# A change to a kernel

A Trainium2 kernel in Tile for eight cores. Each change is traced through the code before it is run; then its result is given, and at the end why.

## The inputs

From the reference program:

~~~python
kernel_name = 'mk_macaron_d1_jaxref_r8_b293f8'
~~~

The reference program's inputs, by name, type and shape, before any split over the cores:

~~~text
L0_attn_x: bfloat16 [2, 2048, 128]
L0_attn_rope_cos: bfloat16 [508, 4]
L0_attn_rope_sin: bfloat16 [508, 4]
L0_attn_wq: bfloat16 [128, 128]
L0_attn_wk: bfloat16 [128, 128]
L0_attn_wv: bfloat16 [128, 128]
L0_attn_wo: bfloat16 [128, 128]
L0_attn_q_norm_w: bfloat16 [8]
L0_attn_k_norm_w: bfloat16 [8]
L0_ffn_gate_w: bfloat16 [8, 128]
L0_ffn_w_gate: bfloat16 [8, 128, 176]
L0_ffn_w_up: bfloat16 [8, 128, 176]
L0_ffn_w_down: bfloat16 [8, 176, 128]
L0_ffn_sw_gate: bfloat16 [128, 176]
L0_ffn_sw_up: bfloat16 [128, 176]
L0_ffn_sw_down: bfloat16 [176, 128]
L0_ffn_shared_gate_w: bfloat16 [1, 128]
~~~

## The kernel

This version passes the check below. Parts that the changes do not touch are left out, as marked.

~~~python
import math
import numpy as np
import ml_dtypes
import concourse.tile as tile
import concourse.bass as bass
from concourse import mybir
A = mybir.ActivationFunctionType
O = mybir.AluOpType
AX = mybir.AxisListType
BF = mybir.dt.bfloat16
F16 = mybir.dt.float16
F32 = mybir.dt.float32
I32 = mybir.dt.int32
GROUPS = [list(range(8))]
NCH = 13
SHIFT = 50.0
BG = 1.8
def input_shard_spec():
    return {}
def _selector():
    s = np.zeros((9, NCH * 128), np.float32)
    for i in range(1584):
        s[i // 176, i] = 1.0
    return s.astype(ml_dtypes.bfloat16)
def _rope_pad():
    t = np.zeros((64, 8), np.float32)
    t[:, 0:4] = 1.0
    return t.astype(ml_dtypes.bfloat16)
class Kern:
    def __init__(self, tc, ins, outs, cp, wp, pp):
        self.tc, self.nc, self.ins, self.out = tc, tc.nc, ins, outs[0]
        self.cp, self.wp, self.pp = cp, wp, pp
    def ps(self, tag, shape, dt, name):
        return self.pp.tile(shape, dt, name=name, tag=tag, bufs=3 if tag == "S" else 1)
    def identity(self):
        nc, cp = self.nc, self.cp
        ones = self.ones = cp.tile([128, 128], F32, name="ones")
        nc.gpsimd.memset(ones[:], 1.0)
        self.mhalf = cp.tile([128, 64], F32, name="mhalf")
        nc.gpsimd.memset(self.mhalf[:], -0.5)
        warm = cp.tile([128, 1], F32, name="warm")
        nc.scalar.activation(warm[:], ones[:, 0:1], A.Silu)
        self.id32 = cp.tile([128, 128], F32, name="id32")
        nc.gpsimd.affine_select(out=self.id32[:], in_=ones[:], compare_op=O.is_equal, fill=0.0, base=0,
                                pattern=[[-1, 128]], channel_multiplier=1)
        self.id16 = cp.tile([128, 128], F16, name="id16")
        nc.gpsimd.tensor_copy(self.id16[:], self.id32[:])
        self.idb = cp.tile([128, 128], BF, name="idb")
        nc.gpsimd.tensor_copy(self.idb[:], self.id32[:])
    def consts(self):
        nc, cp, ins = self.nc, self.cp, self.ins
        with self.tc.high_priority():
            self.identity()
        self.x0 = []
        warm = self.pewarm = cp.tile([128, 512], BF, name="pe_warm")
        nc.vector.memset(warm[:], 0.0)
        pw = self.ps("S", [128, 2, 512], F32, "pe_warm_out")
        for _ in range(20):
            nc.tensor.matmul(pw[:, 0, :], warm[:, 0:128], warm[:], start=True, stop=True)
        pid = nc.sync.partition_id()
        for h in range(2):
            xb = cp.tile([128, 2, 128], BF, name=f"xb{h}")
            x = ins["L0_attn_x"]
            nc.sync.dma_start(out=xb[0:64, 0, :], in_=x[h, bass.ds(pid * 64, 64), :])
            nc.sync.dma_start(out=xb[64:128, 0, :], in_=x[h, bass.ds(pid * 64 + 1536, 64), :])
            nc.sync.dma_start(out=xb[:, 1, :], in_=x[h, bass.ds(pid * 128 + 512, 128), :])
            self.x0.append(xb)
        gw = self.gw = cp.tile([9, 128], BF, name="gw")
        nc.scalar.dma_start(out=gw[0:8, :], in_=ins["L0_ffn_gate_w"][:, :])
        nc.scalar.dma_start(out=gw[8:9, :], in_=ins["L0_ffn_shared_gate_w"][:, :])
        self.wg = cp.tile([128, NCH * 128], BF, name="wg")
        self.wu = cp.tile([128, NCH * 128], BF, name="wu")
        for w, a, b in ((self.wg, "L0_ffn_w_gate", "L0_ffn_sw_gate"), (self.wu, "L0_ffn_w_up", "L0_ffn_sw_up")):
            eng = nc.scalar if w is self.wg else nc.sync
            eng.dma_start(out=w[:, 0:1408].rearrange("p (e i) -> p e i", e=8), in_=ins[a].rearrange("e h i -> h e i"))
            eng.dma_start(out=w[:, 1408:1584], in_=ins[b][:, :])
        self.sel = cp.tile([128, NCH * 128], BF, name="sel")
# ... lines 78 to 80 left out
        self.wd = cp.tile([128, NCH, 128], BF, name="wd")
        nc.sync.dma_start(out=self.wd[:, 0:11, :], in_=ins["L0_ffn_w_down"].rearrange("e i h -> (e i) h").rearrange("(c p) h -> p c h", p=128))
        nc.scalar.dma_start(out=self.wd[:, 11, :], in_=ins["L0_ffn_sw_down"][0:128, :])
        nc.scalar.dma_start(out=self.wd[0:48, 12, :], in_=ins["L0_ffn_sw_down"][128:176, :])
        wraw = self.wraw = cp.tile([128, 4, 128], BF, name="wraw")
        for i, n in enumerate(("wq", "wk", "wv", "wo")):
            (nc.sync if i % 2 else nc.scalar).dma_start(out=wraw[:, i, :], in_=ins["L0_attn_" + n][:, :])
        nw = cp.tile([128, 2, 8], BF, name="nw")
        for i, n in enumerate(("q_norm_w", "k_norm_w")):
            nc.gpsimd.dma_start(out=nw[:, i, :], in_=ins["L0_attn_" + n][:].unsqueeze(0).broadcast_to([128, 8]))
        dram = self.nc.dram_tensor("rope_tab", [512, 8], BF)
        padt = self.nc.inline_tensor(_rope_pad(), name="rope_pad")
# ... lines 93 to 96 left out
        rb = cp.tile([128, 8], BF, name="rb")
        nc.gpsimd.dma_start(out=rb[0:64, :], in_=padt[:, :])
        nc.gpsimd.dma_start(out=rb[64:128, :], in_=dram[bass.ds(pidg * 64, 64), :])
        self.cos = cp.tile([128, 8], F32, name="cos")
        self.sin = cp.tile([128, 8], F32, name="sin")
        c4 = self.cos[:].rearrange("p (d two) -> p d two", two=2)
        s4 = self.sin[:].rearrange("p (d two) -> p d two", two=2)
        for i in range(2):
            nc.gpsimd.tensor_copy(c4[:, :, i], rb[:, 0:4])
        nc.gpsimd.tensor_scalar(s4[:, :, 0], rb[:, 4:8], -1.0, None, op0=O.mult)
        nc.gpsimd.tensor_copy(s4[:, :, 1], rb[:, 4:8])
        self.wqk = cp.tile([128, 2, 16, 8], F32, name="wqk")
        nc.gpsimd.tensor_scalar(self.wqk[:, 0], nw[:, 0:1, :].broadcast_to([128, 16, 8]), 1.0 / math.sqrt(8.0), None, op0=O.mult)
        nc.gpsimd.tensor_copy(self.wqk[:, 1], nw[:, 1:2, :].broadcast_to([128, 16, 8]))
        self.wcos = cp.tile([128, 2, 16, 8], F32, name="wcos")
        self.wsin = cp.tile([128, 2, 16, 8], F32, name="wsin")
# ... lines 113 to 116 left out
        self.qtok, self.ktok, self.vown, self.kall, self.vall, self.kown = [], [], [], [], [], []
        for h in range(2):
            q = cp.tile([128, 2, 4, 4, 32], F16, name=f"qtok{h}")
            k = cp.tile([128, 2, 2, 4, 32], F16, name=f"ktok{h}")
            v = cp.tile([128, 2, 16, 9], F16, name=f"vown{h}")
# ... lines 122 to 128 left out
            self.kown.append(cp.tile([128, 2, 256], F16, name=f"kown{h}"))
            self.kall.append(cp.tile([128, 8, 2, 256], F16, name=f"kall{h}"))
            self.vall.append(cp.tile([128, 8, 2 * 16 * 9], F16, name=f"vall{h}"))
        self.cTs = [cp.tile([128, 256], F16, name=f"cT{i}") for i in range(2)]
        self.qz = [cp.tile([128, 4, 256], F16, name=f"qz{i}") for i in range(2)]
# ... lines 134 to 136 left out
        self.hold = self.tail = False
        self.gwT = None
    def prep_gate(self):
        nc, cp, gw = self.nc, self.cp, self.gw
        pt = self.ps("pv", [128, 9], BF, "pt_gw")
        nc.tensor.transpose(pt[:], gw[:], self.idb[0:9, 0:9])
        self.gwT = cp.tile([128, 9], BF, name="gwT")
        nc.vector.tensor_copy(self.gwT[:, 0:8], pt[:, 0:8])
        nc.vector.tensor_scalar(self.gwT[:, 8:9], pt[:, 8:9], 0.5, None, op0=O.mult)
    def prep_weights(self):
        nc, cp, wraw = self.nc, self.cp, self.wraw
        pw = self.ps("pv", [128, 4, 128], BF, "pt_w")
        for i in range(4):
            nc.tensor.transpose(pw[:, i, :], wraw[:, i, :], self.idb[:])
        self.wqkvo = cp.tile([128, 512], BF, name="wqkvo")
        nc.vector.tensor_copy(self.wqkvo[:], pw[:].rearrange("p a b -> p (a b)"))
    def rsqrt(self, x, scale, eps, n, pre, power=False, pool=True):
        nc, wp = self.nc, self.wp
        v = wp.tile([128, n], F32, name=pre + "_rv", tag=f"rs_v{n}", bufs=2)
        nc.vector.tensor_scalar(v[:], x, scale, eps, op0=O.mult, op1=O.add)
        y = wp.tile([128, n], F32, name=pre + "_rs", tag=f"rs_y{n}", bufs=2)
        if power:
            nc.gpsimd.tensor_tensor(y[:], v[:], self.mhalf[:, 0:n], op=O.pow)
            return y
        sh = wp.tile([128, n], I32, name=pre + "_sh", tag=f"rs_sh{n}", bufs=2)
        nc.vector.tensor_scalar(sh[:], v[:].bitcast(I32), 1, None, op0=O.logical_shift_right)
        nc.vector.tensor_scalar(y[:].bitcast(I32), sh[:], -1.0, float(0x5F3759DF), op0=O.mult, op1=O.add)
        t = wp.tile([128, n], F32, name=pre + "_t", tag=f"rs_t{n}", bufs=2)
        if n > 2 and pool:
            g = nc.gpsimd
            for _ in range(2):
                g.tensor_tensor(t[:], y[:], y[:], op=O.mult)
                g.tensor_tensor(t[:], t[:], v[:], op=O.mult)
                g.tensor_scalar(t[:], t[:], -0.5, 1.5, op0=O.mult, op1=O.add)
                g.tensor_tensor(y[:], y[:], t[:], op=O.mult)
            return y
        for _ in range(2):
            nc.vector.tensor_tensor(t[:], y[:], y[:], op=O.mult)
            nc.vector.scalar_tensor_tensor(t[:], v[:], -0.5, t[:], op0=O.mult, op1=O.mult)
            nc.vector.scalar_tensor_tensor(y[:], t[:], 1.5, y[:], op0=O.add, op1=O.mult)
        return y
    def ln_steps(self, x, pre, split, res):
        nc, wp = self.nc, self.wp
        g = nc.gpsimd
        st = wp.tile([128, 2, 6], F32, name=pre + "_st", tag="ln_st", bufs=2)
        mv = wp.tile([128, 2, 2], F32, name=pre + "_mv", tag="ln_mv", bufs=2)
# ... lines 183 to 187 left out
        rs = self.rsqrt(mv[:, :, 1], 1.0, 1e-5, 2, pre, True)
        yield 1.0
        hi = wp.tile([128, 2, 128], F16, name=pre + "_hi", tag="ln_hi", bufs=2)
# ... lines 191 to 196 left out
        xn = wp.tile([128, 2, 128], F32, name=pre + "_xn", tag="ln_xn", bufs=2)
# ... lines 198 to 201 left out
        lo = wp.tile([128, 2, 128], F16, name=pre + "_lo", tag="ln_lo", bufs=2)
# ... lines 203 to 205 left out
    def gating(self, lg, pre, bg, tag="m"):
        nc, wp = self.nc, self.wp
        e = nc.gpsimd if bg else nc.vector
        t8 = wp.tile([128, 2, 8], F32, name=pre + "_t8", tag="f_t8", bufs=2)
        for j in range(2):
            nc.vector.max(t8[:, j, :], lg[:, j, 0:8])
        yield 0.4
        nb = wp.tile([128, 2], F32, name=pre + "_nb", tag="f_nb", bufs=2)
        e.tensor_tensor(nb[:], t8[:, :, 0], t8[:, :, 1], op=O.add)
        e.tensor_scalar(nb[:], nb[:], -0.5, None, op0=O.mult)
        e.memset(t8[:, :, 2:8], 3.0e38)
        yield 0.7 * bg
        rp = wp.tile([128, 2, 8], F32, name=pre + "_rp", tag="f_rp", bufs=2)
        for j in range(2):
            nc.vector.match_replace(rp[:, j, :], t8[:, j, :], lg[:, j, 0:8], -3.0e38)
        mk = wp.tile([128, 2, 9], F32, name=pre + "_mk", tag="f_mk", bufs=2)
        e.memset(mk[:], 1.0)
        nc.vector.tensor_tensor(mk[:, :, 0:8], rp[:], lg[:, :, 0:8], op=O.not_equal)
        th = wp.tile([128, 2, 9], F32, name=pre + "_th", tag="f_th", bufs=2)
        for j in range(2):
            nc.scalar.activation(th[:, j, 0:8], lg[:, j, 0:8], A.Tanh, bias=nb[:, j:j + 1], scale=1.0)
        nc.scalar.activation(th[:, :, 8], lg[:, :, 8], A.Tanh)
        yield 2.0 * bg
        yield 2.0 * bg
        c = wp.tile([128, 2, 9], F16, name=pre + "_c", tag="f_c", bufs=2)
        nc.vector.scalar_tensor_tensor(c[:], th[:], 1.0, mk[:], op0=O.add, op1=O.mult)
        yield 0.5
        pc = self.ps(tag, [9, 256], F16, pre + "_pc")
        for j in range(2):
            nc.tensor.transpose(pc[:, j * 128:(j + 1) * 128], c[:, j, :], self.id16[:])
        self.cT = self.cTs[self.nc_ % 2]
        self.nc_ += 1
        nc.vector.tensor_copy(self.cT[0:9, :], pc[:])
        yield 0.5
    def spread(self, cT, pre):
        nc = self.nc
        d = nc.dram_tensor(pre + "_cd", [9, 256], F16)
        nc.sync.dma_start(out=d[:, :], in_=cT[0:9, :])
        cb = self.cp.tile([128, NCH, 256], F16, name=pre + "_cb")
        for e in range(9):
            a, end = 176 * e, 176 * e + 176
            while a < end:
                n = min(end, (a // 128 + 1) * 128) - a
                nc.sync.dma_start(out=cb[a % 128:a % 128 + n, a // 128, :], in_=d[e:e + 1, :].broadcast_to([n, 256]))
                a += n
        return cb
    def ffn_bg(self, x, y, pre):
        bg = True
        nc, wp = self.nc, self.wp
        res = []
        yield from self.ln_steps(x, pre, True, res)
        hi, lo = res[0]
        pt = self.ps("m", [128, 4, 128], F16, pre + "_pt")
        for j in range(2):
            nc.tensor.transpose(pt[:, j, :], hi[:, j, :], self.id16[:])
        xT = wp.tile([128, 4, 128], F16, name=pre + "_xT", tag="f_xT", bufs=2)
# ... lines 262 to 266 left out
        pl = self.ps("m", [128, 2, 16], F32, pre + "_pl")
# ... lines 268 to 270 left out
        lg = wp.tile([128, 2, 9], F32, name=pre + "_lg", tag="f_lg", bufs=2)
# ... lines 272 to 274 left out
        cT = self.cT
        hh = wp.tile([128, NCH, 256], F16, name=pre + "_h", tag="f_h", bufs=2)
        cb = self.spread(cT, pre)
        for c0 in range(0, NCH, 2):
            n = min(2, NCH - c0)
            rows = 128 if n == 2 else 48
            def mm(w, rhs, name):
                if self.tail:
                    p = self.ps("S", [128, 2, 512], F32, f"{pre}_{name}{c0}")[:, 0, :]
                    for i in range(n):
                        cc = c0 + i
                        nc.tensor.matmul(p[0:rows, i * 256:(i + 1) * 256], w[:, cc * 128:cc * 128 + rows], rhs, start=True, stop=True)
                    return p[0:rows, 0:n * 256]
                p = self.ps("m", [128, 512], F32, f"{pre}_{name}{c0}")
                for i in (*range(n), 0):
                    cc = c0 + i
                    nc.tensor.matmul(p[0:rows, i * 256:(i + 1) * 256], w[:, cc * 128:cc * 128 + rows], rhs, start=True, stop=True)
                return p[0:rows, 0:n * 256]
            def tl(name):
                return wp.tile([128, 512], F16, name=f"{pre}_{name}{c0}", tag="f_" + name, bufs=2)[0:rows, 0:n * 256]
            hv = hh[0:rows, c0:c0 + n, :].rearrange("p a b -> p (a b)")
            sg = tl("sgb")
            G = mm(self.wg, xhT, "g")
            if self.tail:
                nc.scalar.activation(sg, G, A.Silu)
                yield 0
                U = mm(self.wu, xhT, "u")
                nc.vector.tensor_tensor(hv, U, sg, op=O.mult)
                yield 0
                continue
            th = tl("th")
            nc.scalar.activation(th, G, A.Tanh, scale=0.5)
            nc.vector.scalar_tensor_tensor(sg, th, 1.0, G, op0=O.add, op1=O.mult)
            yield 1.6
            U = mm(self.wu, xhT, "u")
            nc.vector.scalar_tensor_tensor(hv, U, 0.5, sg, op0=O.mult, op1=O.mult)
            yield 1.5
        for c0 in range(0, NCH, 4):
            m = min(4, NCH - c0)
            rows = 128 if m == 4 else 48
            hv = hh[0:rows, c0:c0 + m, :]
            nc.vector.tensor_tensor(hv, hv, cb[0:rows, c0:c0 + m, :], op=O.mult)
            yield 0.3
        po = self.ps("pv" if self.tail else "m", [128, 2, 128], F32, pre + "_po")
        self.hold = True
        for j in range(2):
            for cc in range(NCH):
                rows = 128 if cc < 12 else 48
                nc.tensor.matmul(po[:, j, :], hh[0:rows, cc, j * 128:(j + 1) * 128], self.wd[0:rows, cc, :], start=(cc == 0), stop=(cc == NCH - 1))
                if cc in (4, 9) or (cc == NCH - 1 and not j):
                    yield 0.5 * bg
        nc.vector.scalar_tensor_tensor(y, po[:], 0.25, x[:], op0=O.mult, op1=O.add)
        self.hold = False
        yield 0.4
    def ffn_fg(self, x, y, pre, power=True, tag="m"):
        nc, wp, V = self.nc, self.wp, self.nc.vector
        st = wp.tile([128, 2, 6], F32, name=pre + "_st", tag="ln_st", bufs=2)
        mv = wp.tile([128, 2, 2], F32, name=pre + "_mv", tag="ln_mv", bufs=2)
        for j in range(2):
            V.bn_stats(st[:, j, :], x[:, j, :])
        for j in range(2):
            V.bn_aggr(mv[:, j, :], st[:, j, :])
        rs = self.rsqrt(mv[:, :, 1], 1.0, 1e-5, 2, pre, power)
        yield
        hi = wp.tile([128, 2, 128], F16, name=pre + "_hi", tag="ln_hi", bufs=2)
        for j in range(2):
            V.tensor_scalar(hi[:, j, :], x[:, j, :], mv[:, j, 0:1], rs[:, j:j + 1], op0=O.subtract, op1=O.mult)
        yield
        pt = self.ps(tag, [128, 4, 128], F16, pre + "_pt")
        xT = wp.tile([128, 4, 128], F16, name=pre + "_xT", tag="f_xT", bufs=2)
        for j in range(2):
            nc.tensor.transpose(pt[:, j, :], hi[:, j, :], self.id16[:])
        V.tensor_copy(xT[:, 0:2], pt[:, 0:2])
        xhT = xT[:, 0:2, :].rearrange("p a b -> p (a b)")
        hh = wp.tile([128, NCH, 256], F16, name=pre + "_h", tag="f_h", bufs=2)
        G, S, C = {}, {}, {}
        def span(p):
            n = 2 if p < 6 else 1
            return 2 * p, n, 128 if n == 2 else 48
        def issue(p):
            c0, n, rows = span(p)
            gu = G[p] = self.ps("S", [128, 2, 512], F32, f"{pre}_gu{p}")
            for a, w in ((0, self.wg), (1, self.wu)):
                for i in range(n):
                    cc = c0 + i
                    nc.tensor.matmul(gu[0:rows, a, i * 256:(i + 1) * 256], w[:, cc * 128:cc * 128 + rows], xhT, start=True, stop=True)
            S[p] = wp.tile([128, 512], F16, name=f"{pre}_sg{p}", tag="f_sg", bufs=4)
            nc.scalar.activation(S[p][0:rows, 0:n * 256], gu[0:rows, 0, 0:n * 256], A.Silu)
        def mult(p):
            c0, n, rows = span(p)
            hv = hh[0:rows, c0:c0 + n, :].rearrange("p a b -> p (a b)")
            V.tensor_tensor(hv, G[p][0:rows, 1, 0:n * 256], S[p][0:rows, 0:n * 256], op=O.mult)
        def spread(c0):
            m = min(4, NCH - c0)
            rows = 128 if m == 4 else 48
            cs = wp.tile([128, 4, 256], F16, name=f"{pre}_cs{c0}", tag="f_cs", bufs=2)
            CB = self.ps("S", [128, 2, 512], F32, f"{pre}_cb{c0}")
            cv = CB[:].rearrange("p a b -> p (a b)")
            for i in range(m):
                cc = c0 + i
                nc.tensor.matmul(cv[0:rows, i * 256:(i + 1) * 256], self.sel[:, cc * 128:cc * 128 + rows], self.cT[:], start=True, stop=True)
            C[c0] = cs[0:rows, 0:m].rearrange("p a b -> p (a b)")
            nc.scalar.copy(C[c0], cv[0:rows, 0:m * 256])
        def weigh(c0):
            m = min(4, NCH - c0)
            rows = 128 if m == 4 else 48
            hv = hh[0:rows, c0:c0 + m, :].rearrange("p a b -> p (a b)")
            V.tensor_tensor(hv, hv, C[c0], op=O.mult)
        def down(c0):
            for j in range(2):
                for cc in range(c0, min(c0 + 4, NCH)):
                    rows = 128 if cc < 12 else 48
                    nc.tensor.matmul(po[j][:, 0:128], hh[0:rows, cc, j * 128:(j + 1) * 128], self.wd[0:rows, cc, :], start=(cc == 0), stop=(cc == NCH - 1))
        yield
        issue(0)
        yield
        issue(1)
        yield
        if self.gwT is None:
            self.prep_gate()
        xn = wp.tile([128, 2, 128], F32, name=pre + "_xn", tag="ln_xn", bufs=2)
        for j in range(2):
            V.tensor_scalar(xn[:, j, :], x[:, j, :], mv[:, j, 0:1], rs[:, j:j + 1], op0=O.subtract, op1=O.mult)
        lo = wp.tile([128, 2, 128], F16, name=pre + "_lo", tag="ln_lo", bufs=2)
        V.tensor_tensor(lo[:], xn[:], hi[:], op=O.subtract)
        yield
        for j in range(2):
            nc.tensor.transpose(pt[:, 2 + j, :], lo[:, j, :], self.id16[:])
        V.tensor_copy(xT[:, 2:4], pt[:, 2:4])
        pl = self.ps(tag, [128, 2, 16], F32, pre + "_pl")
        for j in range(2):
            nc.tensor.matmul(pl[:, j, 0:9], xT[:, j, :], self.gwT[:], start=True, stop=False)
            nc.tensor.matmul(pl[:, j, 0:9], xT[:, 2 + j, :], self.gwT[:], start=False, stop=True)
        yield
        lg = wp.tile([128, 2, 9], F32, name=pre + "_lg", tag="f_lg", bufs=2)
        V.tensor_copy(lg[:], pl[:, :, 0:9])
        g = self.gating(lg, pre, False, tag)
        next(g)
        mult(0)
        issue(2)
        yield
        next(g)
        next(g)
        mult(1)
        issue(3)
        yield
        next(g)
        next(g)
        run(g)
        yield
        mult(2)
        spread(0)
        yield
        mult(3)
        weigh(0)
        issue(4)
        po = [self.ps(t, [128, 512], F32, f"{pre}_po{t}") for t in ("m", "pv")]
        yield
        spread(4)
        down(0)
        mult(4)
        weigh(4)
        yield
        issue(5)
        down(4)
        yield
        issue(6)
        spread(8)
        mult(5)
        weigh(8)
        yield
        spread(12)
        mult(6)
        down(8)
        weigh(12)
        yield
        down(12)
        for j in range(2):
            V.scalar_tensor_tensor(y[:, j], po[j][:, 0:128], 0.25, x[:, j, :], op0=O.mult, op1=O.add)
        yield
    def qkv(self, x, h, bg):
        nc, wp, e = self.nc, self.wp, self.nc.vector
        pre = f"a{h}"
        if bg:
            res = []
            yield from self.ln_steps(x, pre, False, res)
            hi = res[0][0]
        else:
            st = wp.tile([128, 2, 6], F32, name=pre + "_st", tag="ln_st", bufs=2)
            mv = wp.tile([128, 2, 2], F32, name=pre + "_mv", tag="ln_mv", bufs=2)
            for j in range(2):
                e.bn_stats(st[:, j, :], x[:, j, :])
            for j in range(2):
                e.bn_aggr(mv[:, j, :], st[:, j, :])
            rs = self.rsqrt(mv[:, :, 1], 1.0, 1e-5, 2, pre, True)
            yield
            hi = wp.tile([128, 2, 128], F16, name=pre + "_hi", tag="ln_hi", bufs=2)
            for j in range(2):
                e.tensor_scalar(hi[:, j, :], x[:, j, :], mv[:, j, 0:1], rs[:, j:j + 1], op0=O.subtract, op1=O.mult)
        pt = self.ps("m", [128, 2, 128], F16, pre + "_pt")
        for j in range(2):
            nc.tensor.transpose(pt[:, j, :], hi[:, j, :], self.id16[:])
        xT = wp.tile([128, 2, 128], F16, name=pre + "_xT", tag="a_xT", bufs=2)
        nc.vector.tensor_copy(xT[:], pt[:])
        yield 0.7
        raw = wp.tile([128, 2, 384], F32, name=pre + "_raw", tag="a_raw", bufs=1)
        sq = wp.tile([128, 2, 256], F32, name=pre + "_sq", tag="a_sq", bufs=1)
        if bg:
            for j in range(2):
                p = self.ps("m", [128, 512], F32, f"{pre}_qkv{j}")
                nc.tensor.matmul(p[:, 0:384], xT[:, j, :], self.wqkvo[:, 0:384], start=True, stop=True)
                nc.vector.tensor_copy(raw[:, j], p[:, 0:384])
                yield 1.2
            nc.gpsimd.tensor_copy(self.vown[h][:, :, :, 0:8], raw[:, :, 256:384].rearrange("p j (h d) -> p j h d", d=8))
            nc.vector.tensor_tensor(sq[:], raw[:, :, 0:256], raw[:, :, 0:256], op=O.mult)
            yield 0.6
        else:
            ps = [self.ps("m", [128, 512], F32, pre + "_qkv0"), self.ps("pv", [128, 512], F32, pre + "_qkv1")]
            for j in range(2):
                nc.tensor.matmul(ps[j][:, 0:384], xT[:, j, :], self.wqkvo[:, 0:384], start=True, stop=True)
            for j in range(2):
                nc.scalar.activation(sq[:, j, 128:256], ps[j][:, 128:256], A.Square)
            for j in range(2):
                nc.scalar.copy(raw[:, j, 0:256], ps[j][:, 0:256])
            for j in range(2):
                nc.scalar.copy(self.vown[h][:, j, :, 0:8], ps[j][:, 256:384].rearrange("p (h d) -> p h d", d=8))
            nc.scalar.activation(sq[:, :, 0:128], raw[:, :, 0:128], A.Square)
            yield
        v5 = "p (t g s) d -> p t g (s d)"
        def stat(a):
            p = f"{pre}{a}"
            ss = wp.tile([128, 2, 16], F32, name=p + "_ss", tag="a_ss", bufs=2)
            nc.vector.tensor_reduce(ss[:], sq[:, :, 128 * a:128 * a + 128].rearrange("p j (h d) -> p j h d", d=8), axis=AX.X, op=O.add)
            return self.rsqrt(ss[:].rearrange("p j h -> p (j h)"), 0.125, 1e-6, 32, p, False, bg)
        if bg:
            rsd = {a: stat(a) for a in (1, 0)}
            for _ in range(3):
                yield 1.6
        for a in (1, 0):
            p = f"{pre}{a}"
            if not bg:
                rs = stat(a)
                yield
            else:
                rs = rsd[a]
            qn = wp.tile([128, 32, 8], F32, name=p + "_qn", tag="a_qn", bufs=2)
            src = raw[:, :, 128 * a:128 * a + 128].rearrange("p j (h d) -> p j h d", d=8)
            e.tensor_tensor(qn[:].rearrange("p (j h) d -> p j h d", j=2), src, rs[:].rearrange("p (j h) -> p j h", j=2).unsqueeze(3).broadcast_to([128, 2, 16, 8]), op=O.mult)
            t1 = wp.tile([128, 16, 8], F32, name=p + "_t1", tag="a_t1", bufs=2)
            t2 = wp.tile([128, 16, 8], F32, name=p + "_t2", tag="a_t2", bufs=2)
            e.tensor_tensor(t1[:], qn[:, 0:16], self.wcos[:, a], op=O.mult)
            for i in range(2):
                e.tensor_tensor(t2[:, :, i::2], qn[:, 0:16, 1 - i::2], self.wsin[:, a, :, i::2], op=O.mult)
            t1v, t2v = t1[:].rearrange(v5, t=2, g=4), t2[:].rearrange(v5, t=2, g=4)
            if a:
                e.tensor_tensor(self.ktok[h][:, 0, :, :, 0:16], t1v, t2v, op=O.add)
                e.tensor_tensor(self.ktok[h][:, 1, :, :, 0:16], qn[:, 16:32].rearrange(v5, t=2, g=4), self.wqk[:, 1].rearrange(v5, t=2, g=4), op=O.mult)
                pk = self.ps("m", [128, 2, 256], F16, pre + "_pk")
                for t in range(2):
                    for j in range(2):
                        nc.tensor.transpose(pk[:, t, j * 128:(j + 1) * 128], self.ktok[h][:, j, t].rearrange("p g c -> p (g c)"), self.id16[:])
                nc.vector.tensor_copy(self.kown[h][:], pk[:])
                self.exchange(h)
            else:
                w = self.wqk[:, 0].rearrange(v5, t=2, g=4)
                q1 = qn[:, 16:32].rearrange(v5, t=2, g=4)
                for hg in range(4):
                    t, s = divmod(hg, 2)
                    sl = slice(8 * s, 8 * s + 8)
                    e.tensor_tensor(self.qtok[h][:, 0, hg, :, sl], t1v[:, t, :, sl], t2v[:, t, :, sl], op=O.add)
                    nc.gpsimd.tensor_tensor(self.qtok[h][:, 1, hg, :, sl], q1[:, t, :, sl], w[:, t, :, sl], op=O.mult)
            yield 1.2
        yield 1.6
    def qT(self, h, hg, name, pool, tag):
        nc = self.nc
        pq = self.ps("m", [128, 256], F16, f"{name}_pq")
        for j in range(2):
            nc.tensor.transpose(pq[:, j * 128:(j + 1) * 128], self.qtok[h][:, j, hg].rearrange("p g c -> p (g c)"), self.id16[:])
        t = pool.tile([128, 256], F16, name=name, tag=tag, bufs=8)
        nc.vector.tensor_copy(t[:], pq[:])
        return t
    def exchange(self, h):
        with self.tc.collective(replica_groups=GROUPS, shared_outs=[self.kall[h][:], self.vall[h][:]], sems=2) as cc:
            sk, sv = cc.sems
            n = cc.remote_dma_broadcast_einops(self.kall[h][:].rearrange("p r t k -> p r (t k)"), self.kown[h][:].rearrange("p t k -> p (t k)"), remote_sem=sk, repeat="R p f -> S p R f")
            m = cc.remote_dma_broadcast_einops(self.vall[h][:], self.vown[h][:].rearrange("p j h d -> p (j h d)"), remote_sem=sv, repeat="R p f -> S p R f")
            cc.wait_inc(sk, n, acquire=[self.kall[h][:]])
            cc.wait_inc(sv, m, acquire=[self.vall[h][:]])
    def max_hg(self, h, hg):
        nc = self.nc
        t = hg // 2
        mx = self.wp.tile([128, 2, 4], F32, name=f"mx{h}{hg}", tag="mx", bufs=3)
        q0 = self.qT(h, hg, f"q0{h}{hg}", self.wp, "q0")
        qz = self.qz[self.nz % 2]
        self.nz += 1
        for g in range(4):
            sl = slice(32 * g, 32 * g + 32)
            nc.gpsimd.tensor_copy(qz[sl, g, :], q0[sl, :])
        yield 0.8
        first = not (h or hg)
        if first:
            for p in range(2):
                pm = self.ps("S", [128, 2, 512], F32, f"pm{h}{hg}{p}")
                for i in range(2):
                    nc.tensor.matmul(pm[:, i, :], qz[:, 2 * p + i, 0:128], self.kall[h][:, :, t, 64:128], start=True, stop=True)
                nc.vector.tensor_reduce(mx[:, 0, 2 * p:2 * p + 2], pm[:], axis=AX.X, op=O.max)
        for g in range(0 if first else 4):
            pm = self.ps("m", [128, 8, 64], F32, f"pm{h}{hg}{g}")
            for n in (4, 8):
                nc.tensor.matmul(pm[:, 0:n], qz[:, g, 0:128], self.kall[h][:, 0:n, t, 64:128], start=True, stop=True)
            nc.vector.reduce_max(mx[:, 0, g:g + 1], pm[:].rearrange("p a b -> p (a b)"), axis=AX.X)
            yield 1.5
        if first:
            pm = self.ps("S", [128, 2, 512], F32, f"pn{h}{hg}")[:, 0, 0:256].rearrange("p (a b) -> p a b", a=4)
        else:
            pm = self.ps("m", [128, 4, 64], F32, f"pn{h}{hg}")
        for g in range(4):
            nc.tensor.matmul(pm[:, g, :], qz[:, g, 128:256], self.kall[h][:, 0, t, 64:128], start=True, stop=True)
        nc.vector.tensor_reduce(mx[:, 1, :], pm[:], axis=AX.X, op=O.max)
        yield 0.9
        nc.vector.tensor_scalar(self.qtok[h][:, :, hg, :, 16], mx[:], -1.0, -SHIFT, op0=O.mult, op1=O.add)
        yield 0.3
        self.qt[h, hg] = self.qT(h, hg, f"qT{h}{hg}", self.wp, "qT")
        yield 0.35
    def finish_hg(self, h, hg):
        nc, wp = self.nc, self.wp
        t, s = divmod(hg, 2)
        ot = wp.tile([128, 256], F32, name=f"ot{h}{hg}", tag="t_ot", bufs=2)
        nc.vector.tensor_copy(ot[:], self.pv[:])
        yield 0.35
        pot = self.ps("m", [128, 2, 4, 32], F32, f"pot{h}{hg}")
        for j in range(2):
            nc.tensor.transpose(pot[:, j].rearrange("p g c -> p (g c)"), ot[:, j * 128:(j + 1) * 128], self.id32[:])
        rl = self.rl[:, h, hg]
        nc.vector.reciprocal(rl, pot[:, :, :, 8])
        nc.vector.tensor_tensor(self.at[h][:, :, t, :, s, :], pot[:, :, :, 0:8], rl.unsqueeze(3).broadcast_to([128, 2, 4, 8]), op=O.mult)
        yield 0.5
    def project(self, h):
        nc, wp = self.nc, self.wp
        pa = self.ps("m", [128, 2, 128], F16, f"pa{h}")
        for j in range(2):
            nc.tensor.transpose(pa[:, j, :], self.at[h][:, j].rearrange("p t g s d -> p (t g s d)"), self.id16[:])
        aT = wp.tile([128, 2, 128], F16, name=f"aT{h}", tag="t_aT", bufs=2)
        nc.vector.tensor_copy(aT[:], pa[:])
        yield 0.4
        pw = self.ps("m", [128, 2, 128], F32, f"pw{h}")
        for j in range(2):
            nc.tensor.matmul(pw[:, j, :], aT[:, j, :], self.wqkvo[:, 384:512], start=True, stop=True)
        nc.vector.tensor_tensor(self.x2[h][:], pw[:], self.x1[h][:], op=O.add)
        yield 0.4
    def scores(self, h, hg, r):
        nc = self.nc
        t = hg // 2
        qT = self.qt[h, hg]
        S = [self.ps("S", [128, 2, 512], F32, f"S{h}{hg}{r}{sp}") for sp in range(2)]
        for j in range(2):
            for g in range(4):
                nc.tensor.matmul(S[g // 2][:, g % 2, j * 256:(j + 1) * 256], self.kall[h][32 * g:32 * g + 32, r, t, j * 128:(j + 1) * 128],
                                 qT[32 * g:32 * g + 32, :], start=True, stop=True, tile_position=(32 * g, 0))
        return S
    def exps(self, h, hg, r, S):
        P = []
        for sp in range(2):
            p = self.wp.tile([128, 2, 512], BF, name=f"P{h}{hg}{r}{sp}", tag="P", bufs=6)
            self.nc.scalar.activation(p[:], S[sp][:], A.Exp)
            P.append(p)
        return P
    def values(self, h, hg, r, P):
        t, s = divmod(hg, 2)
        v = self.vall[h][:, r, :].rearrange("p (j h d) -> p j h d", j=2, d=9)
        for j in range(2):
            for g in range(4):
                self.nc.tensor.matmul(self.pv[32 * g:32 * g + 9, :], v[:, j, 8 * t + 2 * g + s, :], P[g // 2][:, g % 2, j * 256:(j + 1) * 256],
                                      start=(r == 0 and j == 0), stop=(r == 7 and j == 1), tile_position=(0, 32 * g))
    def attention(self, bg):
        seq = [(h, hg, r) for h in range(2) for hg in range(4) for r in range(8)]
        S = self.scores(*seq[0])
        prev, left = None, 0.0
        for i, (h, hg, r) in enumerate(seq):
            left = min(left + BG, BG)
            P = self.exps(h, hg, r, S)
            if i + 1 < len(seq):
                n = seq[i + 1]
                while (n[0], n[1]) not in self.qt:
                    next(bg)
                S = self.scores(*n)
            fin = prev is not None and prev[2] == 7
            if left > 0 and not fin:
                left -= next(bg, 9.0)
            if prev is not None:
                self.values(*prev)
                if fin:
                    while self.hold:
                        next(bg)
                    run(self.finish_hg(prev[0], prev[1]))
                    self.finished.add(prev[0:2])
                    left = 0.0
            prev = (h, hg, r, P)
            while left >= 0.6:
                left -= next(bg, 9.0)
        self.values(*prev)
        while self.hold:
            next(bg)
        run(self.finish_hg(1, 3))
    def attention_exact(self, h):
        nc, wp = self.nc, self.wp
        for hg in range(4):
            nc.vector.memset(self.qtok[h][:, :, hg, :, 16], 0.0)
            q0 = self.qT(h, hg, f"qX{h}{hg}", wp, "q0")
            em = wp.tile([128, 2, 2, 4], F32, name=f"em{h}{hg}", tag="em", bufs=2)
# ... lines 685 to 687 left out
                        pm = self.ps("S", [128, 2, 512], F32, f"em{h}{hg}{g}{j}{p}")
# ... lines 689 to 700 left out
    def check(self):
        nc, cp = self.nc, self.cp
        rl = self.rl[:].rearrange("p a b c d -> p (a b c d)")
        ok = cp.tile([128, 64], F32, name="ok")
        nc.vector.tensor_scalar(ok[:], rl, 1.0e-36, None, op0=O.is_ge)
        nc.vector.scalar_tensor_tensor(ok[:], rl, 1.0e25, ok[:], op0=O.is_le, op1=O.mult)
        cnt = cp.tile([128, 1], F32, name="okc")
        nc.vector.reduce_sum(cnt[:], ok[:], axis=AX.X)
        pc = self.ps("m", [1, 1], F32, "okp")
        nc.tensor.matmul(pc[:], cnt[:], self.ones[:, 0:1], start=True, stop=True)
        bad = cp.tile([1, 1], I32, name="bad")
        nc.vector.tensor_scalar(bad[:], pc[:], -1.0, 8192.0, op0=O.mult, op1=O.add)
        return nc.values_load(bad[0:1, 0:1], min_val=0, max_val=8192)
    def chain(self, *gens):
        for g in gens:
            yield from g
    def output(self):
        nc = self.nc
        ya = self.cp.tile([128, 8, 512], BF, name="yall")
        with self.tc.collective(replica_groups=GROUPS, shared_outs=[ya[:]], sems=1) as cc:
            (s,) = cc.sems
            n = cc.remote_dma_broadcast_einops(ya[:], self.y[:].rearrange("p h j c -> p (h j c)"), remote_sem=s, repeat="R p f -> S p R f")
            cc.wait_inc(s, n, acquire=[ya[:]])
        yv = ya[:].rearrange("p r (h j c) -> p r h j c", h=2, j=2)
        for h in range(2):
# ... lines 726 to 728 left out
            nc.gpsimd.dma_start(out=o[1536:2048].rearrange("(r p) c -> p r c", p=64), in_=yv[64:128, :, h, 0, :])
def run(g):
    for _ in g:
        pass
def kernel(tc, ins, outs):
    with tc.sbuf_pool(name="cp", bufs=1) as cp, tc.sbuf_pool(name="wp", bufs=2) as wp, tc.psum_pool(name="pp", bufs=1) as pp:
        k = Kern(tc, ins, outs, cp, wp, pp)
        k.qt, k.nz, k.finished = {}, 0, set()
        k.at = [cp.tile([128, 2, 2, 4, 2, 8], F16, name=f"at{h}") for h in range(2)]
        k.x1 = [cp.tile([128, 2, 128], F32, name=f"x1{h}") for h in range(2)]
        k.x2 = [cp.tile([128, 2, 128], F32, name=f"x2{h}") for h in range(2)]
        k.y = cp.tile([128, 2, 2, 128], BF, name="yb")
        k.rl = cp.tile([128, 2, 4, 2, 4], F32, name="rl")
        k.consts()
        E = mybir.EngineType
        def work():
            for hg in (1, 2, 3):
                yield from k.max_hg(0, hg)
            yield from k.qkv(k.x1[1], 1, True)
            for hg in range(4):
                yield from k.max_hg(1, hg)
            while (0, 3) not in k.finished:
                yield 9.0
            yield from k.project(0)
            yield from k.ffn_bg(k.x2[0], k.y[:, 0], "f20")
        def adv(g, n=1):
            for _ in range(n):
                next(g, None)
        nc = tc.nc
        bg = work()
        with tc.manual_schedule(engines={E.PE, E.Activation, E.DVE}):
            run(k.ffn_fg(k.x0[0], k.x1[0], "f10", False))
            qa = k.qkv(k.x1[0], 0, False)
            fb = k.ffn_fg(k.x0[1], k.x1[1], "f11", True, "S")
            adv(qa)
            k.prep_weights()
            adv(fb)
            adv(qa)
            adv(fb)
            adv(qa)
            adv(fb, 3)
            adv(qa)
            adv(qa)
            adv(fb, 2)
            run(qa)
            gm = k.max_hg(0, 0)
            adv(gm)
            adv(fb, 4)
            run(gm)
            run(fb)
            ex = wp.tile([128, 1], F32, name="exp_set")
            nc.scalar.activation(ex[:], k.x1[1][:, 0, 0:1], A.Exp, scale=0.0)
            k.pv = k.ps("pv", [128, 256], F32, "pv")
            nc.vector.memset(k.pv[:], 0.0)
            k.attention(bg)
            k.tail = True
            run(k.project(1))
            ft = k.ffn_fg(k.x2[1], k.y[:, 1], "f21")
            adv(ft)
            adv(bg, 2)
            adv(ft)
            adv(bg, 2)
            adv(ft)
            for _ in range(6):
                adv(ft)
                adv(bg, 2)
            run(bg)
            bad = k.check()
            run(ft)
        with tc.If(bad != 0):
            for h in range(2):
                k.pv = k.ps("pv", [128, 256], F32, f"pvx{h}")
                nc.vector.memset(k.pv[:], 0.0)
                k.attention_exact(h)
                run(k.project(h))
                run(k.ffn_fg(k.x2[h], k.y[:, h], f"g2{h}"))
        k.output()
~~~

## The check

Each version is built for the chip and then run in the instruction-level simulator with its race detector on. The run must end, and the outputs must be finite and agree with the reference within bounds. A version can fail by a data race, a semaphore race, a deadlock, NaN or inf, wrong values, a read of memory that it has not written, or a refusal by the build. The simulator fills memory that was never written with NaN and refuses most reads of bytes that still belong to an earlier tile. Tile gives a tile its slot at its first write; tiles of one tag take their slots in the order in which the code first writes them, while other ready work may be reordered; a deadlock over slots is found when the kernel is built.

## Change 1, to the kernel above

~~~diff
--- before.py
+++ after.py
@@ -55,7 +55,7 @@
         warm = self.pewarm = cp.tile([128, 512], BF, name="pe_warm")
         nc.vector.memset(warm[:], 0.0)
         pw = self.ps("S", [128, 2, 512], F32, "pe_warm_out")
-        for _ in range(20):
+        for _ in range(16):
             nc.tensor.matmul(pw[:, 0, :], warm[:, 0:128], warm[:], start=True, stop=True)
         pid = nc.sync.partition_id()
         for h in range(2):
@@ -326,7 +326,7 @@
         nc.vector.scalar_tensor_tensor(y, po[:], 0.25, x[:], op0=O.mult, op1=O.add)
         self.hold = False
         yield 0.4
-    def ffn_fg(self, x, y, pre, power=True, tag="m"):
+    def ffn_fg(self, x, y, pre, power=True, late=False):
         nc, wp, V = self.nc, self.wp, self.nc.vector
         st = wp.tile([128, 2, 6], F32, name=pre + "_st", tag="ln_st", bufs=2)
         mv = wp.tile([128, 2, 2], F32, name=pre + "_mv", tag="ln_mv", bufs=2)
@@ -336,11 +336,13 @@
             V.bn_aggr(mv[:, j, :], st[:, j, :])
         rs = self.rsqrt(mv[:, :, 1], 1.0, 1e-5, 2, pre, power)
         yield
+        if self.gwT is None:
+            self.prep_gate()
         hi = wp.tile([128, 2, 128], F16, name=pre + "_hi", tag="ln_hi", bufs=2)
         for j in range(2):
             V.tensor_scalar(hi[:, j, :], x[:, j, :], mv[:, j, 0:1], rs[:, j:j + 1], op0=O.subtract, op1=O.mult)
         yield
-        pt = self.ps(tag, [128, 4, 128], F16, pre + "_pt")
+        pt = self.ps("S" if late else "m", [128, 4, 128], F16, pre + "_pt")
         xT = wp.tile([128, 4, 128], F16, name=pre + "_xT", tag="f_xT", bufs=2)
         for j in range(2):
             nc.tensor.transpose(pt[:, j, :], hi[:, j, :], self.id16[:])
@@ -385,66 +387,100 @@
                 for cc in range(c0, min(c0 + 4, NCH)):
                     rows = 128 if cc < 12 else 48
                     nc.tensor.matmul(po[j][:, 0:128], hh[0:rows, cc, j * 128:(j + 1) * 128], self.wd[0:rows, cc, :], start=(cc == 0), stop=(cc == NCH - 1))
+        def low():
+            xn = wp.tile([128, 2, 128], F32, name=pre + "_xn", tag="ln_xn", bufs=2)
+            for j in range(2):
+                V.tensor_scalar(xn[:, j, :], x[:, j, :], mv[:, j, 0:1], rs[:, j:j + 1], op0=O.subtract, op1=O.mult)
+            lo = wp.tile([128, 2, 128], F16, name=pre + "_lo", tag="ln_lo", bufs=2)
+            V.tensor_tensor(lo[:], xn[:], hi[:], op=O.subtract)
+            return lo
+        def logits(lo, pt):
+            for j in range(2):
+                nc.tensor.transpose(pt[:, 2 + j, :], lo[:, j, :], self.id16[:])
+            V.tensor_copy(xT[:, 2:4], pt[:, 2:4])
+            pl = self.ps("m", [128, 2, 16], F32, pre + "_pl")
+            for j in range(2):
+                nc.tensor.matmul(pl[:, j, 0:9], xT[:, j, :], self.gwT[:], start=True, stop=False)
+                nc.tensor.matmul(pl[:, j, 0:9], xT[:, 2 + j, :], self.gwT[:], start=False, stop=True)
+            lg = wp.tile([128, 2, 9], F32, name=pre + "_lg", tag="f_lg", bufs=2)
+            return lg, pl
+        def rest():
+            lo = low()
+            yield 1.2
+            lg, pl = logits(lo, self.ps("m", [128, 4, 128], F16, pre + "_pt2"))
+            yield 0.7
+            V.tensor_copy(lg[:], pl[:, :, 0:9])
+            yield 0.3
+            yield from self.gating(lg, pre, True)
+            cb = self.spread(self.cT, pre)
+            for _ in range(4):
+                yield 1.6
+            for c0 in range(0, NCH, 4):
+                m = min(4, NCH - c0)
+                rows = 128 if m == 4 else 48
+                hv = hh[0:rows, c0:c0 + m, :]
+                V.tensor_tensor(hv, hv, cb[0:rows, c0:c0 + m, :], op=O.mult)
+                yield 0.4
+            po = self.ps("m", [128, 2, 128], F32, pre + "_po")
+            self.hold = True
+            for j in range(2):
+                for cc in range(NCH):
+                    rows = 128 if cc < 12 else 48
+                    nc.tensor.matmul(po[:, j, :], hh[0:rows, cc, j * 128:(j + 1) * 128], self.wd[0:rows, cc, :], start=(cc == 0), stop=(cc == NCH - 1))
+                    if cc in (4, 9) or (cc == NCH - 1 and not j):
+                        yield 0.5
+            V.scalar_tensor_tensor(y[:], po[:], 0.25, x[:], op0=O.mult, op1=O.add)
+            self.hold = False
+            yield 0.4
         yield
-        issue(0)
+        if late:
+            self.rest = rest
+            for p in range(3):
+                issue(p)
+                yield
+            for p in range(7):
+                mult(p)
+                if p < 4:
+                    issue(p + 3)
+                yield
+            return
+        for p in range(3):
+            issue(p)
+        lo = low()
+        mult(0)
+        lg, pl = logits(lo, pt)
+        mult(1)
+        issue(3)
+        V.tensor_copy(lg[:], pl[:, :, 0:9])
         yield
-        issue(1)
-        yield
-        if self.gwT is None:
-            self.prep_gate()
-        xn = wp.tile([128, 2, 128], F32, name=pre + "_xn", tag="ln_xn", bufs=2)
-        for j in range(2):
-            V.tensor_scalar(xn[:, j, :], x[:, j, :], mv[:, j, 0:1], rs[:, j:j + 1], op0=O.subtract, op1=O.mult)
-        lo = wp.tile([128, 2, 128], F16, name=pre + "_lo", tag="ln_lo", bufs=2)
-        V.tensor_tensor(lo[:], xn[:], hi[:], op=O.subtract)
-        yield
-        for j in range(2):
-            nc.tensor.transpose(pt[:, 2 + j, :], lo[:, j, :], self.id16[:])
-        V.tensor_copy(xT[:, 2:4], pt[:, 2:4])
-        pl = self.ps(tag, [128, 2, 16], F32, pre + "_pl")
-        for j in range(2):
-            nc.tensor.matmul(pl[:, j, 0:9], xT[:, j, :], self.gwT[:], start=True, stop=False)
-            nc.tensor.matmul(pl[:, j, 0:9], xT[:, 2 + j, :], self.gwT[:], start=False, stop=True)
-        yield
-        lg = wp.tile([128, 2, 9], F32, name=pre + "_lg", tag="f_lg", bufs=2)
-        V.tensor_copy(lg[:], pl[:, :, 0:9])
-        g = self.gating(lg, pre, False, tag)
+        g = self.gating(lg, pre, False)
         next(g)
-        mult(0)
-        issue(2)
-        yield
+        mult(2)
+        issue(4)
         next(g)
         next(g)
-        mult(1)
-        issue(3)
+        mult(3)
+        issue(5)
+        next(g)
         yield
-        next(g)
+        mult(4)
         next(g)
         run(g)
+        spread(0)
+        mult(5)
+        issue(6)
         yield
-        mult(2)
-        spread(0)
-        yield
-        mult(3)
+        po = [self.ps(t, [128, 512], F32, f"{pre}_po{t}") for t in ("m", "pv")]
         weigh(0)
-        issue(4)
-        po = [self.ps(t, [128, 512], F32, f"{pre}_po{t}") for t in ("m", "pv")]
-        yield
         spread(4)
+        mult(6)
         down(0)
-        mult(4)
         weigh(4)
         yield
-        issue(5)
+        spread(8)
         down(4)
-        yield
-        issue(6)
-        spread(8)
-        mult(5)
+        spread(12)
         weigh(8)
-        yield
-        spread(12)
-        mult(6)
         down(8)
         weigh(12)
         yield
@@ -493,33 +529,25 @@
             for j in range(2):
                 nc.tensor.matmul(ps[j][:, 0:384], xT[:, j, :], self.wqkvo[:, 0:384], start=True, stop=True)
             for j in range(2):
-                nc.scalar.activation(sq[:, j, 128:256], ps[j][:, 128:256], A.Square)
+                nc.scalar.activation(sq[:, j, :], ps[j][:, 0:256], A.Square)
             for j in range(2):
                 nc.scalar.copy(raw[:, j, 0:256], ps[j][:, 0:256])
             for j in range(2):
                 nc.scalar.copy(self.vown[h][:, j, :, 0:8], ps[j][:, 256:384].rearrange("p (h d) -> p h d", d=8))
-            nc.scalar.activation(sq[:, :, 0:128], raw[:, :, 0:128], A.Square)
             yield
         v5 = "p (t g s) d -> p t g (s d)"
-        def stat(a):
-            p = f"{pre}{a}"
-            ss = wp.tile([128, 2, 16], F32, name=p + "_ss", tag="a_ss", bufs=2)
-            nc.vector.tensor_reduce(ss[:], sq[:, :, 128 * a:128 * a + 128].rearrange("p j (h d) -> p j h d", d=8), axis=AX.X, op=O.add)
-            return self.rsqrt(ss[:].rearrange("p j h -> p (j h)"), 0.125, 1e-6, 32, p, False, bg)
-        if bg:
-            rsd = {a: stat(a) for a in (1, 0)}
-            for _ in range(3):
-                yield 1.6
+        ss = wp.tile([128, 2, 2, 16], F32, name=pre + "_ss", tag="a_ss", bufs=2)
+        for a in range(2):
+            nc.vector.tensor_reduce(ss[:, a], sq[:, :, 128 * a:128 * a + 128].rearrange("p j (h d) -> p j h d", d=8), axis=AX.X, op=O.add)
+        rs2 = self.rsqrt(ss[:].rearrange("p a j h -> p (a j h)"), 0.125, 1e-6, 64, pre, False, bg)
+        for _ in range(3 if bg else 1):
+            yield 1.6
         for a in (1, 0):
             p = f"{pre}{a}"
-            if not bg:
-                rs = stat(a)
-                yield
-            else:
-                rs = rsd[a]
+            rs = rs2[:, 32 * a:32 * a + 32]
             qn = wp.tile([128, 32, 8], F32, name=p + "_qn", tag="a_qn", bufs=2)
             src = raw[:, :, 128 * a:128 * a + 128].rearrange("p j (h d) -> p j h d", d=8)
-            e.tensor_tensor(qn[:].rearrange("p (j h) d -> p j h d", j=2), src, rs[:].rearrange("p (j h) -> p j h", j=2).unsqueeze(3).broadcast_to([128, 2, 16, 8]), op=O.mult)
+            e.tensor_tensor(qn[:].rearrange("p (j h) d -> p j h d", j=2), src, rs.rearrange("p (j h) -> p j h", j=2).unsqueeze(3).broadcast_to([128, 2, 16, 8]), op=O.mult)
             t1 = wp.tile([128, 16, 8], F32, name=p + "_t1", tag="a_t1", bufs=2)
             t2 = wp.tile([128, 16, 8], F32, name=p + "_t2", tag="a_t2", bufs=2)
             e.tensor_tensor(t1[:], qn[:, 0:16], self.wcos[:, a], op=O.mult)
@@ -564,14 +592,22 @@
         nc = self.nc
         t = hg // 2
         mx = self.wp.tile([128, 2, 4], F32, name=f"mx{h}{hg}", tag="mx", bufs=3)
-        q0 = self.qT(h, hg, f"q0{h}{hg}", self.wp, "q0")
+        first = not (h or hg)
         qz = self.qz[self.nz % 2]
         self.nz += 1
+        if first:
+            pq = self.ps("m", [128, 256], F16, f"q0{h}{hg}_pq")
+            for j in range(2):
+                nc.tensor.transpose(pq[:, j * 128:(j + 1) * 128], self.qtok[h][:, j, hg].rearrange("p g c -> p (g c)"), self.id16[:])
+        else:
+            q0 = self.qT(h, hg, f"q0{h}{hg}", self.wp, "q0")
         for g in range(4):
             sl = slice(32 * g, 32 * g + 32)
-            nc.gpsimd.tensor_copy(qz[sl, g, :], q0[sl, :])
+            if first:
+                (nc.scalar.copy if g % 2 else nc.vector.tensor_copy)(qz[sl, g, :], pq[sl, :])
+            else:
+                nc.gpsimd.tensor_copy(qz[sl, g, :], q0[sl, :])
         yield 0.8
-        first = not (h or hg)
         if first:
             for p in range(2):
                 pm = self.ps("S", [128, 2, 512], F32, f"pm{h}{hg}{p}")
@@ -742,7 +778,9 @@
         k.consts()
         E = mybir.EngineType
         def work():
-            for hg in (1, 2, 3):
+            yield from k.max_hg(0, 1)
+            yield from k.rest()
+            for hg in (2, 3):
                 yield from k.max_hg(0, hg)
             yield from k.qkv(k.x1[1], 1, True)
             for hg in range(4):
@@ -759,37 +797,30 @@
         with tc.manual_schedule(engines={E.PE, E.Activation, E.DVE}):
             run(k.ffn_fg(k.x0[0], k.x1[0], "f10", False))
             qa = k.qkv(k.x1[0], 0, False)
-            fb = k.ffn_fg(k.x0[1], k.x1[1], "f11", True, "S")
+            fb = k.ffn_fg(k.x0[1], k.x1[1], "f11", True, True)
             adv(qa)
             k.prep_weights()
             adv(fb)
             adv(qa)
             adv(fb)
             adv(qa)
-            adv(fb, 3)
+            adv(fb, 4)
             adv(qa)
             adv(qa)
-            adv(fb, 2)
             run(qa)
             gm = k.max_hg(0, 0)
             adv(gm)
-            adv(fb, 4)
-            run(gm)
             run(fb)
             ex = wp.tile([128, 1], F32, name="exp_set")
-            nc.scalar.activation(ex[:], k.x1[1][:, 0, 0:1], A.Exp, scale=0.0)
+            nc.scalar.activation(ex[:], k.id32[:, 0:1], A.Exp)
+            run(gm)
             k.pv = k.ps("pv", [128, 256], F32, "pv")
             nc.vector.memset(k.pv[:], 0.0)
             k.attention(bg)
             k.tail = True
             run(k.project(1))
             ft = k.ffn_fg(k.x2[1], k.y[:, 1], "f21")
-            adv(ft)
-            adv(bg, 2)
-            adv(ft)
-            adv(bg, 2)
-            adv(ft)
-            for _ in range(6):
+            for _ in range(5):
                 adv(ft)
                 adv(bg, 2)
             run(bg)
~~~

### Trace

**Step 1. Hunks in order.**
- PE warm-up goes from 20 matmuls to 16 on one "S" tile.
- `ffn_fg` takes `late` in place of `tag`. `prep_gate` ("pv") moves ahead of `hi`. `pt` is "S" when late, else "m".
- New closures are `low`, `logits` and `rest`. `rest` uses "m" for `_pt2`, `_pl`, `_pc`, `_po`, plus a DRAM tensor `f11_cd` and a cp tile `f11_cb`. The foreground order of issue/mult/spread/weigh/down is rewritten.
- `qkv`: one Square per j over 256 columns, one `ss` [128,2,2,16], one `rsqrt` with n=64.
- `max_hg(0,0)`: `qz` is filled from PSUM `pq` by ACT and DVE.
- `work()`: `k.rest()` sits between `max_hg(0,1)` and `max_hg(0,2)`.
- Driver: new `adv` counts, the Exp warm-up reads `id32`, and the tail loop is 5 trips.

**Step 2. PSUM size.** "S" is 3 × 4 KiB = 6 banks, "m" is 1 and "pv" is 1, eight in all. The late `pt` [128,4,128] F16 is 1 KiB and fits an "S" slot. Sixteen warm matmuls each carry `start=True`, so no value depends on the count.

**Step 3. f10: do the three S slots jam under manual order?** G0, G1 and G2 fill them. `low`, `mult(0)`, `logits` and `mult(1)` come before `issue(3)`, so G0 is free. `mult(2)` precedes `issue(4)` and `mult(3)` precedes `issue(5)`. At `spread(0)` only G5 is unread, since `mult(4)` is earlier. `mult(5)` follows and then `issue(6)`. At `spread(4)` G6 and CB4 are live, two of three. `f_sg` has four slots and at most three unread. `f_cs` has two: cs8 needs `weigh(0)` and cs12 needs `weigh(4)`, both traced earlier.

**Step 4. f10: "m" and the gating.** `pl` needs `pt` freed, and `V.tensor_copy(xT[:, 2:4], pt[:, 2:4])` is just before it. `lg` is copied before the gating, so `pc` can have the bank. `gating` has six yields. Calls 1, 2-3, 4 and 5, then `run(g)`, bring `self.cT` into being before `spread(0)`. `po` on "m" follows the `cT` copy, and "pv" was left by `prep_gate`. Every `weigh` has its mults: 0,1 / 2,3 / 4,5 / 6. The last chunk has 1584−1536 = 48 rows, as coded.

**Step 5. f11 late in the driver.** Its yields are stats, hi, pt, three issues, seven mults. `adv(fb)` twice and `adv(fb, 4)` end after `issue(2)`, with all three S slots unread. Does anything need "S" before `run(fb)`? The rest of `qa` uses "m" (`pk`), and `adv(gm)` uses "m" (`pq`) and stops at 0.8. Both stay off "S". `run(fb)` begins with `mult(0)` and frees a slot for `issue(3)`. `run(gm)` then takes S tiles that are reduced at once.

**Step 6. Tiles held from f11 until `rest`.** `mv`, `rs` (`rs_y2`), `hi`, `xT` and `hh` stay live. The two `ln_mv` and `rs_y2` slots hold a0 and f11. `ln_hi` is written f10, a0, f11, and f10's is dead. `max_hg(0,1)` uses none of these. The a1 `qkv` comes after `rest` and takes a0's slots. `f_h` goes f10, f11, f20, f21; f20 takes f10's and f21 comes after `rest`. No cycle arises.

**Step 7. qkv statistics.** `ss` flattens as (a j h), so the slice `rs2[:, 32*a:32*a + 32]` is j,h for that a. The 64-wide DVE Newton loop serves the foreground and the Pool loop the background; both operate in SBUF. `sq[:, j, :]` is 256 wide and `ps[j][:, 0:256]` matches. Names such as `a0_rv` repeat; `project(h)` is already called twice in the kernel with fixed names `pa{h}`, so repetition is accepted by the build.

**Step 8. qz from PSUM.** F16 reads of PSUM by ACT and DVE are legal by the Trainium skill's PSUM page. Each copy keeps quadrant g on both sides. Different quadrants may be accessed together, and Tile serializes a same-bank pair anyway. Off-block zeroing of `qz` is in left-out lines and is untouched.

**Step 9. `pl` is held over a yield in `rest`.** `logits` writes `pl` ("m"), then `yield 0.7`, then the `lg` copy. If `finish_hg` ran in that gap, `pot` would wait for "m" while DVE's reciprocal stood ahead of the `lg` copy: a deadlock. By hand:
- i=0: costs 0.8 and 1.5, left −0.5. i=1: −0.2. i=2: 0.1. i=3: 0.3.
- i=4: 0.9, 0.3, 0.35, left 0.25, and `qt[0,1]` is set.
- i=5: `low` 1.2, left about 0.6, then `logits`, or `logits` at i=6 if rounding falls below.
- i=6: the `lg` copy and two gating yields; in the other case the copy also follows in i=6.

The first `finish_hg` is at i=8. The gap closes two trips earlier on either rounding.

**Step 10. `po` in `rest`.** Trips i=7 and 9 take 2.0 each, i=10 finishes `cT` and starts `spread`, i=11-13 take 1.6 each, and i=14 weighs. At i=15 the loop `while (n[0], n[1]) not in self.qt: next(bg)` drives `rest` and `max_hg(0,2)` to the end, so `po` is read and `hold` cleared before i=16. ACT already has P for i=15, and background PE work needs only "m". After that, i=31 forces (1,0) likewise, so f20 starts near i=50 and is in its chunk loop near i=57.

**Step 11. Tail.** `ft` steps: stats, hi, pt ("m" held), the big step, gating up to call 4. Two background steps fall while `pt` is held; by step 10 they are `tail` chunks on "S". After the big step G2 and G3 are unread, later G4 and G5, leaving one slot. Each background chunk tile is read before its yield, so one suffices. Background `po` is "pv", and `ft`'s `po` is written only in `run(ft)`, after `run(bg)`. `check()` uses "m", free since the `lg` copy. `ffn_bg` holds its own `cT` locally. Part of `ffn_bg` and `ln_steps` is left out and is not guessed at.

**Step 12. Values and order.** `rest` uses 0.25 on weights (tanh+1)·mask and a full Silu·up product, equal to the foreground formula. `x1[1]` is written by `rest` before `qkv(k.x1[1], ...)` in the same generator. `xT`, `hi` and `gwT` all exist by then. The Exp warm-up reads `id32`, filled in `identity`. `f11_cb` adds 6656 B per partition; the rough total is near 150 KiB against 208, so space is ample. Its unwritten rows 48-127 of chunk 12 are never read.

**Step 13. Weighing.** No fault was reached. The riskiest new access is `pl` on "m" across a yield, closed by the trip count of step 9 (copied by i=6, first `fin` at i=8). Next is three G tiles in flight, closed by `mult(0)` and `mult(1)` ahead of `issue(3)`. The forecast is that the version passes, with slot deadlock in the unseen parts as the residual risk.

Verdict before the run: it passes the check (chance of passing: 82 in 100).

### Result

The version passed the check.

## Why change 1 passed

A near version deadlocked:

~~~text
concourse.bass_interp.DeadlockException: Deadlock detected!
Tile f20_po_2827 (needed by I-2828, InstMatmult from kernel.py::323) is waiting for a slot of tag 'pv' of pool 'pp' (bufs=1); all of that tag's slots are held by f21_popv_2807.
If the tiles on a line above must be live at the same time, raise bufs= for their tag or give some of them another tag.
Core 0, ins I-2829, InstMatmult from kernel.py::323 deadlocked waiting for instruction I-2828, InstMatmult from kernel.py::323 to start in instruction I-2829
Core 0, ins I-2830, InstMatmult from kernel.py::323 deadlocked waiting for instruction I-2829, InstMatmult from kernel.py::323 to start in instruction I-2830
[cut]
~~~

From that version to this one:

~~~diff
--- before.py
+++ after.py
@@ -821,10 +821,5 @@
             run(k.project(1))
             ft = k.ffn_fg(k.x2[1], k.y[:, 1], "f21")
-            adv(ft)
-            adv(bg, 2)
-            adv(ft)
-            adv(bg, 2)
-            adv(ft)
-            for _ in range(6):
+            for _ in range(5):
                 adv(ft)
                 adv(bg, 2)
~~~

The version could most easily have broken in the tail, where two users share tag "pv", which has one slot. `ffn_bg` takes `self.ps("pv" if self.tail else "m", ...)` for `f20_po`, and `ffn_fg` takes "pv" for the second tile of its `po`, `f21_popv`.

The shortened `ffn_fg` first writes `po` in its seventh advance (`down(0)`) and reads it in the ninth, after `down(12)`. With `for _ in range(5)`, `ft` stops inside the gating. `run(bg)` then writes and reads `f20_po`, and only `run(ft)` writes `f21_popv`.

The near version kept the old pacing, 1+1+1+6 = 9 advances of `ft`, with `adv(bg, 2)` after each but the third. Its message says `f20_po_2827` waits for "pv" held by `f21_popv_2807`. PE order is manual. The f20 matmul I-2828 was therefore traced after f21's `down(0)` but before the f21 matmuls that let DVE read and free the slot, so the wait closes on itself.

The kernel before the change also made nine advances, but its longer generator had not yet written `po` by the ninth. The deciding rule, that a tile takes its slot at its first write, is stated under "The check"; the message names the pair and reports that `f21_popv` still held the slot.

On a chip. No chip run of this version is shown, and a pass in the simulator leaves that open.

The trace in hindsight. The forecast was right. Step 11 decided it: `ft`'s `po` "is written only in `run(ft)`, after `run(bg)`". Recounting gives five advances (stats, hi, pt, big step, gating to its fourth yield), with the first write of `po` in the seventh. Step 13 ranked `pl` on "m" and three G tiles as riskiest; the near run shows that "pv" in the tail was the closer edge. The pass settles the doubts on slot deadlock and on the repeated tile name `a0_rv`. The "near 150 KiB" total in step 12 was an estimate, and steps 8 and 11 left `qz` zeroing and parts of `ffn_bg` unseen.

To carry over. When a manually ordered generator is shortened and advanced beside another, recount which advance first writes a tile of a one-slot tag, and check that the other generator's tile of that tag is written and read wholly before that write or after its last read.
